# A change to a kernel

A Trainium2 kernel in raw Bass. Each change is traced through the code before it is run; then its result is given, and at the end why.

## The inputs

From the reference program:

~~~python
kernel_name = 'mk_gnn_ffn_d1_gnn_r64_172ed7'
~~~

The reference program's inputs, by name, type and shape:

~~~text
x: float32 [128, 768]
src: int32 [4096]
dst: int32 [4096]
L0_gnn_W1: float32 [768, 6144]
L0_gnn_a_src1: float32 [8, 768]
L0_gnn_a_dst1: float32 [8, 768]
L0_gnn_b1: float32 [6144]
L0_gnn_W2: float32 [6144, 768]
L0_gnn_a_src2: float32 [1, 768]
L0_gnn_a_dst2: float32 [1, 768]
L0_gnn_b2: float32 [768]
L0_ffn_Wg: float32 [768, 8]
L0_ffn_bg: float32 [8]
L0_ffn_W1: float32 [8, 768, 3072]
L0_ffn_b1: float32 [8, 3072]
L0_ffn_W2: float32 [8, 3072, 768]
L0_ffn_b2: float32 [8, 768]
L0_ffn_Wv: float32 [768]
L0_ffn_bv: float32 []
L0_ffn_Wm: float32 [768]
L0_ffn_bm: float32 []
L0_ffn_Wo: float32 [2, 768]
L0_ffn_bo: float32 [768]
L0_ffn_bk_scale: float32 []
~~~

## The kernel

This version passes the check below. Parts that the changes do not touch are left out, as marked.

~~~python
import concourse.bass as bass
from concourse import mybir
from contextlib import ExitStack
P = 128
N = 128
D = 768
HEADS = 8
EDGES = 4096
EXPERTS = 8
HID = 3072
KT = D // P
HB = D // 2
QU = HID // D
CAP = 64
ROUNDS = EXPERTS
RING = 9
SLOTS = 16
KEEP = 12
EPS = 1e-5
VMAX = 3.0
FCLAMP = 10.0
NEG = -1e30
FAR = 1e18
CL = 8
CH = N // CL
BACK = 32
CP = BACK + CH
GC = 4
CHUNK_SCALE = 2.3 ** -CL
GROUP = 4
SMALL = 11
GNN_HALVES = 2 * 2 * HEADS
ROUND_HALVES = 2 * 2 * QU
EARLY = 3
ATONCE = 6
WARM = (6, 4, 9, 13, 2, 9, 4, 6, 4, 4, 8, 20)
SLOT_OF = (12, 9, 10, 11, 13, 5, 6, 7, 14, 8, 0, 1, 2, 3, 4, 15)
UNITS = [("up", 0), ("up", 1), ("down", 0), ("up", 2), ("down", 1), ("up", 3), ("down", 2), ("down", 3)]
def gnn_moe_kernel(nc, x, src, dst, gw1, gas1, gad1, gb1, gw2, gas2, gad2, gb2,
                   wg, bg, w1, b1, w2, b2, wv, bv, wm, bm, wo, bo, bks, out):
    f32, f32r, bf16, i32 = mybir.dt.float32, mybir.dt.float32r, mybir.dt.bfloat16, mybir.dt.int32
    ALU, ACT = mybir.AluOpType, mybir.ActivationFunctionType
    AX = mybir.AxisListType.X
    V, S, G, T = nc.vector, nc.scalar, nc.gpsimd, nc.tensor
    ctx = ExitStack()
    with ctx:
        ctx.enter_context(nc.allow_non_contiguous_dma(reason="the gate's columns, 768 words each"))
        def sem(name):
            return ctx.enter_context(nc.semaphore(name))
        base = (nc.sbuf_base + 31) // 32 * 32
        ctx.enter_context(nc.sbuf_tensor("slab", [P, (nc.sbuf_usable_end - base - 64) // 4], f32))
        top = [base]
        def size(shape, dt):
            n = 2 if dt == bf16 else 4
            for s in shape[1:]:
                n *= s
            return (n + 31) // 32 * 32
        def place(name, shape, dt=f32):
            t = nc.alloc_sbuf_tensor_at(name, shape, dt, offset=top[0])
            top[0] += size(shape, dt)
            return t
        def region(tenants):
            first, end, got = top[0], top[0], []
            for tensors in tenants:
                top[0] = first
                got += [place(*t) for t in tensors]
                end = max(end, top[0])
            top[0] = end
            return got
        first_slot = top[0]
# ... lines 71 to 74 left out
        src_hot, dst_hot, early_rows, eluT = region([
            [("src_hot", [P, 8, P], bf16), ("dst_hot", [P, 8, P], bf16), ("early_rows", [1, 3, 2, D])],
            [("eluT", [P, HEADS * KT, P])]])
        slots = [nc.alloc_sbuf_tensor_at(f"slot{i}", [P, 3, D], f32, offset=first_slot + i * 3 * D * 4)
                 for i in range(SLOTS)]
        assert top[0] == first_slot + SLOTS * 3 * D * 4
        (rows, cf_w, cf_v, cf_t, cf_m, cf_mm, cf_s, cf_x, cf_n, cf_p, cf_b, cf_y, cf_th, cf_q, cf_r, cf_a,
         cf_d, cf_c, cf_g, cf_e, cf_f, cf_pre, cf_px, cf_sx) = region([
             [("rows", [1, 2, D])],
# ... lines 84 to 91 left out
            [("att2_rows", [P, 2, D]), ("gb2_rows", [P, 2, D])],
            [("wo_rows", [P, 2, D]), ("wv_rows", [P, 2, D])]])
        x1 = place("x1", [P, D])
        xc = place("xc", [P, D])
        xn = place("xn", [P, D])
        xT = place("xT", [P, KT, P])
        (att_e, att_p, att_T, elu_y, elu_e, spare, h2_sb, wide_i, wide, gathered, upper, biased, hidden, y_sb, place_now,
         place_T) = region([
             [("att_e", [P, GROUP, P]), ("att_p", [P, GROUP, P]), ("att_T", [P, GROUP, P]),
              ("elu_y", [P, 2, 3, P]), ("elu_e", [P, 2, 3, P])],
             [("spare", [P, 3, GROUP, P]), ("h2_sb", [P, D])],
             [("wide_i", [P, 2, P], i32), ("wide", [P, 2, P])],
             [("gathered", [P, KT, CAP]), ("upper", [P, 2, HB]), ("biased", [P, 3, 2, CAP]),
              ("hidden", [P, 2, 3, 2, CAP]), ("y_sb", [P, HB]), ("place_now", [P, CAP]),
              ("place_T", [P, P])]])
        counts = place("counts", [P, P])
        mask_bias = place("mask_bias", [P, P])
# ... lines 109 to 117 left out
        ones = place("ones", [P, P])
# ... lines 119 to 123 left out
        b1_T = place("b1_T", [P, EXPERTS + 1, QU * KT])
# ... lines 125 to 149 left out
        top16 = place("top16", [1, 16])
        keep = place("keep", [P, 1])
# ... lines 152 to 165 left out
        ps = ctx.enter_context(nc.psum_tensor("ps", [P, 8, 512], f32))
        def col(i, n=1):
            return small[:, i:i + n]
        SUM, MEAN, VAR, RSTD, MX, SS, RS = 0, 1, 2, 3, 4, 12, 20
        TOPP, VSUM, VSLOT, SCORE, VBASE, SMAX, IDX = 28, 29, 30, 31, 32, 33, 34
        gnn_in = [sem(f"gnn_in{i}") for i in range(RING)]
        moe_in = [sem(f"moe_in{i}") for i in range(ROUND_HALVES)]
        used = sem("used")
        x_based = sem("x_based")
        x_in, edges_in, small_in = sem("x_in"), sem("edges_in"), sem("small_in")
# ... lines 176 to 188 left out
        alpha_used = sem("alpha_used")
        att_scores, att_shift, att_exp = sem("att_scores"), sem("att_shift"), sem("att_exp")
        att_prob, att_turned, att_ready = sem("att_prob"), sem("att_turned"), sem("att_ready")
        agg_done, elu_in, elu_exp, elu_ready = sem("agg_done"), sem("elu_in"), sem("elu_exp"), sem("elu_ready")
# ... lines 193 to 196 left out
        score_ready, score_turned, thr_ready, thr_done = (sem("score_ready"), sem("score_turned"),
                                                          sem("thr_ready"), sem("thr_done"))
        upper_ready = sem("upper_ready")
        turned, biased_ready, gelu_done = sem("turned"), sem("biased_ready"), sem("gelu_done")
        y_ready, scattered = sem("y_ready"), sem("scattered")
        place_ready, place_turned, place_T_ready = (sem("place_ready"), sem("place_turned"),
                                                    sem("place_T_ready"))
# ... lines 204 to 207 left out
        v_ready, v_turned = sem("v_ready"), sem("v_turned")
        cf_init, cf_ready, cf_moved = sem("cf_init"), sem("cf_ready"), sem("cf_moved")
        final_ready, out_done = sem("final_ready"), sem("out_done")
        def used_in(r, pos):
            return GNN_HALVES + ROUND_HALVES * r + 2 * pos
        def half_unit(i):
            return slots[SLOT_OF[i]]
        def blocks(t):
            return t.rearrange("p (b c) -> p b c", b=2)
        block = ctx.enter_context(nc.Block())
        @block.sync
        def _(sp):
            def gnn_half(n):
                unit, half = n // 2, n % 2
                if unit < HEADS:
                    rows_ = gw1[half * 3 * P:(half + 1) * 3 * P, unit * D:(unit + 1) * D]
                    return rows_.rearrange("(k p) c -> p k c", p=P)
                at = (unit - HEADS) * D + half * 3 * P
                return gw2[at:at + 3 * P, :].rearrange("(p k) c -> p k c", p=P)
            sp.dma_start(x_sb[:, :], x).then_inc(x_in, 16)
            for n in range(GNN_HALVES):
                if n >= RING:
                    sp.wait_ge(used, n - RING + 1)
                sp.dma_start(slots[n % RING][:, :, :], gnn_half(n)).then_inc(gnn_in[n % RING], 16)
                if n == 0:
                    for j, vectors in enumerate((gas1, gad1)):
                        sp.dma_start(early_rows[0:1, :, j, :], vectors[0:EARLY, :].unsqueeze(0)).then_inc(early_in, 16)
            def load_round(r, e, first=False):
                for i in range(ROUND_HALVES):
                    kind, q = UNITS[i // 2]
                    half = i % 2
                    if kind == "up":
                        view = w1[e, half * 3 * P:(half + 1) * 3 * P, q * D:(q + 1) * D]
                        view = view.rearrange("(k p) c -> p k c", p=P)
                    else:
                        view = w2[e, q * D + half * 3 * P:q * D + (half + 1) * 3 * P, :]
                        view = view.rearrange("(p k) c -> p k c", p=P)
                    if first:
                        slot = SLOT_OF[i]
                        if slot < RING:
                            sp.wait_ge(used, GNN_HALVES - (GNN_HALVES - 1 - slot) % RING)
                        elif slot < RING + 3:
                            sp.wait_ge(alpha_used, HEADS)
                            sp.wait_ge(agg_done, 2 * HEADS)
                        elif slot == RING + 3:
                            sp.wait_ge(alpha_used, HEADS)
                        else:
                            sp.wait_ge(x_based, 1)
                            sp.wait_ge(used, 2 * HEADS + 2 * (2, 5, HEADS)[slot - RING - 4])
                    else:
                        sp.wait_ge(used, GNN_HALVES + ROUND_HALVES * (r - 1) + i + 1)
                    sp.dma_start(half_unit(i)[:, :, :], view).then_inc(moe_in[i], 16)
            load_round(0, 0, first=True)
            with sp.Fori(1, ROUNDS) as r:
                load_round(r, r)
            sp.wait_ge(route_ready, 1)
            rounds = sp.value_load(route[0:1, 0:1], min_val=ROUNDS, max_val=ROUNDS + 1)
            expert = sp.value_load(route[0:1, 1:2], min_val=0, max_val=EXPERTS - 1)
            with sp.If(rounds > ROUNDS):
                load_round(ROUNDS, expert)
            sp.end_ifs()
            sp.wait_ge(final_ready, 1)
            sp.dma_start(out, xc[:, :]).then_inc(out_done, 16)
            sp.wait_ge(out_done, 16)
        @block.gpsimd
        def _(pool):
# ... lines 274 to 282 left out
            def fetch(i, landed):
                for j in range(2):
                    pool.dma_start(places[i][:, j, :], pairs[i][j]).then_inc(landed, 16)
# ... lines 286 to 291 left out
            def spread_pair(i):
                if i >= EARLY:
                    pool.wait_ge(row_in, 32 * (max(i, HEADS - 1 if i >= ATONCE else ATONCE - 1) - EARLY + 1))
                if 2 <= i < HEADS:
                    pool.wait_ge(alpha_used, i - 1)
                target = att_rows[:, i % 2, :, :] if i < HEADS else targets[i - HEADS][:, :, :]
                n = 1 if i == HEADS + 1 else 2
# ... lines 299 to 325 left out
        def _(act):
# ... lines 327 to 341 left out
            def take_head(h):
                act.wait_ge(used, 2 * (h + 1))
                b = 2 * (h % 2)
                S.activation(blocks(h_sb[:, h, :]), ps[:, b:b + 2, 0:HB], ACT.Identity,
                             scale=col(RSTD)).then_inc(h_ready, 1)
            def exponents(a, n):
                act.wait_ge(att_shift, a + 1)
                S.activation(att_p[:, 0:n, :], att_e[:, 0:n, :], ACT.Exp).then_inc(att_exp, 1)
            def elu_exponent(k):
                act.wait_ge(elu_in, k + 1)
                S.activation(elu_e[:, k % 2, :, :], elu_e[:, k % 2, :, :], ACT.Exp).then_inc(elu_exp, 1)
            act.wait_ge(rstd_ready, 1)
            for h in range(3):
                take_head(h)
            act.wait_ge(bias_done, 1)
            S.copy(gb1_T[:, :, :].rearrange("p k g -> p (k g)"), ps[:, 4, 0:HEADS * KT])
            S.copy(b1_T[:, 0:EXPERTS, :].rearrange("p e (g k) -> p k (e g)", k=3),
# ... lines 359 to 370 left out
            for k in range(8, 16):
                elu_exponent(k)
            act.wait_ge(used, GNN_HALVES)
            S.copy(blocks(h2_sb[:, :]), ps[:, 0:2, 0:HB]).then_inc(h2_ready, 1)
            act.wait_ge(att_shift, 3)
            S.activation(att_p[:, 0, :], att_e[:, 0, :], ACT.Exp, bias=col(MX)).then_inc(att_exp, 1)
            act.wait_ge(xT_done, 4)
            S.copy(xT[:, 3:KT, :].rearrange("p k t -> p (k t)"), ps[:, 6, 0:HB]).then_inc(xT_second, 1)
            act.wait_ge(gate_in, 1)
            S.activation(prob[:, :], prob[:, :], ACT.Exp)
            S.activation(col(SCORE), logit[:, EXPERTS:EXPERTS + 1], ACT.Exp, scale=-1.0).then_inc(gate_exp, 1)
            S.preload_act_table(ACT.Gelu_apprx_tanh)
            act.wait_ge(hot_turned, 1)
            S.copy(hot_T[:, :], ps[0:EXPERTS, 7, 0:P]).then_inc(hot_T_ready, 1)
            def round_(r, first=False):
                def take_upper(q):
                    act.wait_ge(used, used_in(r, UNITS.index(("up", q)) + 1))
                    S.copy(upper[:, q % 2, :], ps[:, q % 2, 0:HB]).then_inc(upper_ready, 1)
                def gelu(q):
                    act.wait_ge(biased_ready, QU * r + q + 1)
                    S.activation(hidden[:, q % 2, :, :, :], biased[:, :, :, :],
                                 ACT.Gelu_apprx_tanh).then_inc(gelu_done, 1)
                if not first:
                    take_y(r)
                take_upper(0)
                act.wait_ge(place_turned, r + 1)
                S.copy(place_T[:, :], ps[:, 5, HB:512]).then_inc(place_T_ready, 1)
                gelu(0)
                for q in range(1, QU):
                    take_upper(q)
                    gelu(q)
            def take_y(n):
                act.wait_ge(used, used_in(n, 0))
                S.copy(y_sb[:, :], ps[:, 4, 0:HB]).then_inc(y_ready, 1)
            round_(0, first=True)
            act.wait_ge(spread, HEADS + 4)
            act.wait_ge(minus_ready, 1)
            S.activation(wo_rows[:, 0, :], wo_rows[:, 0, :], ACT.Identity, scale=bk_c[:, :])
            S.activation(wo_rows[:, 1, :], wo_rows[:, 1, :], ACT.Identity, scale=minus_bk[:, :])
            S.activation(wv_rows[:, 1, :], wv_rows[:, 1, :], ACT.Identity, scale=bk_c[:, :]).then_inc(rows_scaled, 1)
            act.wait_ge(route_ready, 1)
            rounds = act.value_load(route[0:1, 0:1], min_val=ROUNDS, max_val=ROUNDS + 1)
            with act.Fori(1, rounds) as r:
                round_(r)
            act.wait_ge(last_dot, 1)
            take_y(rounds)
        @block.vector
        def _(dve):
            steps = [0]
            def step(ins):
                steps[0] += 1
                ins.then_inc(dve_step, 1)
                dve.wait_ge(dve_step, steps[0])
# ... lines 424 to 435 left out
            def normalise(source, i):
                step(V.tensor_scalar(col(MEAN), col(SUM), 1.0 / D, None, ALU.mult))
                V.tensor_scalar(xc[:, :], source[:, :], col(MEAN), None, ALU.subtract).then_inc(xc_ready, 1)
                dve.wait_ge(xc_ready, i)
                step(V.tensor_tensor_reduce(out=xn[:, :], in0=xc[:, :], in1=xc[:, :], scale=1.0, scalar=0.0,
                                            op0=ALU.mult, op1=ALU.add, accum_out=col(SS)))
                V.tensor_scalar(col(VAR), col(SS), 1.0 / D, EPS, ALU.mult, ALU.add).then_inc(var_ready, 1)
            def take_xT(i):
                dve.wait_ge(xT_done, 2 * i - 1)
                V.tensor_copy(xT[:, 0:3, :].rearrange("p k t -> p (k t)"), ps[:, 5, 0:HB]).then_inc(xT_first, 1)
                if i == 1:
                    dve.wait_ge(xT_done, 2)
                    V.tensor_copy(xT[:, 3:KT, :].rearrange("p k t -> p (k t)"), ps[:, 6, 0:HB]).then_inc(xT_first, 1)
# ... lines 449 to 454 left out
            def hot_edges(c):
                if c:
                    dve.wait_ge(hot_used, c)
                for j, target in ((0, src_hot), (1, dst_hot)):
                    last = V.tensor_tensor(target[:, :, :], free_f[:, :].unsqueeze(1).to_broadcast([P, 8, P]),
                                           edges_f[:, j, 8 * c:8 * c + 8].unsqueeze(2).to_broadcast([P, 8, P]),
                                           ALU.is_equal)
                last.then_inc(hot_ready, 1)
            def take_counts():
                dve.wait_ge(hot_used, 4)
                V.tensor_copy(counts[:, :], ps[:, 7, 0:P])
                step(V.tensor_scalar(mask_bias[:, :], ps[:, 7, 0:P], 0.0, NEG, ALU.is_equal, ALU.mult))
            def head_alpha(h):
                dve.wait_ge(h_ready, h + 1)
                dve.wait_ge(spread, h + 1)
                for j in range(2):
                    dot = V.tensor_tensor_reduce(out=xc[:, :], in0=h_sb[:, h, :], in1=att_rows[:, h % 2, j, :],
                                                 scale=1.0, scalar=0.0, op0=ALU.mult, op1=ALU.add,
                                                 accum_out=alpha[:, j, h:h + 1])
                    if j == 0:
                        step(dot)
                dot.then_inc(alpha_used, 1)
                dve.wait_ge(alpha_used, h + 1)
            def attention(a, n, dst_alpha, turned_at):
                R = ps[:, 4, 0:n * P].rearrange("p (h s) -> p h s", h=n)
# ... lines 480 to 494 left out
            def elu(k):
                shape = [P, 3, P]
                y, e = elu_y[:, k % 2, :, :], elu_e[:, k % 2, :, :]
                dve.wait_ge(agg_done, k + 1)
                if k >= 2:
                    dve.wait_ge(elu_ready, k - 1)
                step(V.tensor_tensor(y, ps[:, 5 + k % 2, 0:HB].rearrange("p (j t) -> p j t", j=3),
                                     gb1_T[:, :, k].unsqueeze(2).to_broadcast(shape), ALU.add))
                V.tensor_scalar(e, y, 0.0, None, ALU.min).then_inc(elu_in, 1)
                step(V.tensor_scalar(y, y, 0.0, None, ALU.max))
                if k % 8:
                    elu_out(k - 1)
            def elu_out(k):
                dve.wait_ge(elu_exp, k + 1)
                V.scalar_tensor_tensor(out=eluT[:, 3 * k:3 * k + 3, :], in0=elu_e[:, k % 2, :, :], scalar=-1.0,
                                       in1=elu_y[:, k % 2, :, :], op0=ALU.add, op1=ALU.add).then_inc(elu_ready, 1)
# ... lines 511 to 612 left out
            step(V.tensor_scalar(col(SCORE), col(SCORE), 1.0, None, ALU.add))
            V.reciprocal(col(SCORE), col(SCORE)).then_inc(score_ready, 1)
            step(V.reciprocal(col(TOPP), col(SS)))
            V.tensor_scalar(hot_top[:, :], hot, col(TOPP), None, ALU.mult)
            V.tensor_scalar(place_top[:, :], slot_no[:, :, :].rearrange("p a j -> p (a j)"), rank[:, 0:1],
                            col(TOPP), ALU.is_equal, ALU.mult).then_inc(top_ready, 1)
            def take_gathered(r_done, bank):
                dve.wait_ge(gather_done, r_done)
                view = ps[:, bank, 0:HB].rearrange("p (k j) -> p k j", k=KT)
                V.tensor_copy(gathered[:, :, :], view).then_inc(gathered_ready, 1)
            take_gathered(1, 5)
            dve.wait_ge(score_turned, 1)
            step(V.tensor_copy(score_row[:, 0, :], ps[0:1, 4, 0:P]))
            step(V.max(top16[:, 0:8], score_row[:, 0, :]))
            step(V.match_replace(out=score_row[:, 1, :], in_to_replace=top16[:, 0:8],
                                 in_values=score_row[:, 0, :], imm_value=-1.0))
            V.max(top16[:, 8:16], score_row[:, 1, :]).then_inc(thr_ready, 1)
            dve.wait_ge(small_in, 16 * SMALL)
            V.tensor_scalar(minus_bk[:, :], bk_c[:, :], -1.0, None, ALU.mult).then_inc(minus_ready, 1)
# ... lines 632 to 636 left out
            step(V.reduce_sum(b1_T[:, EXPERTS, :], b1_over[:, :, :].rearrange("p e j -> p j e"), AX))
            def take_threshold():
                dve.wait_ge(thr_done, 1)
                step(V.tensor_scalar(keep[:, :], col(SCORE), ps[:, 2, HB:HB + 1], None, ALU.is_ge))
                V.tensor_scalar(own_step[:, :], step_mask[:, :], keep[:, :], None, ALU.mult)
            def round_(r, first=False):
                def add_bias(q):
                    dve.wait_ge(turned, QU * r + q + 1)
                    if not (first and q == 0):
                        dve.wait_ge(gelu_done, QU * r + q)
                    V.tensor_tensor(biased[:, :, :, :],
                                    ps[:, 2 + q % 2, 0:HB].rearrange("p (k b j) -> p k b j", k=3, b=2),
                                    b1_T[:, bass.ds(r, 1), q * KT:(q + 1) * KT]
                                    .rearrange("p o (b k) -> p k (o b)", b=2)
                                    .unsqueeze(3).to_broadcast([P, 3, 2, CAP]),
                                    ALU.add).then_inc(biased_ready, 1)
                add_bias(0)
                dve.wait_ge(place_turned, r + 1)
                V.tensor_scalar(place_top[:, :], slot_no[:, :, :].rearrange("p a j -> p (a j)"),
                                rank[:, bass.ds(r + 1, 1)], col(TOPP), ALU.is_equal, ALU.mult)
                V.tensor_scalar(place_now[:, :], slot_no[:, 0, :], rank[:, bass.ds(r + 1, 1)], None,
                                ALU.is_equal).then_inc(place_ready, 1)
                add_bias(1)
                add_bias(2)
                if first:
                    take_threshold()
                take_gathered(r + 2, 5)
                add_bias(3)
            round_(0, first=True)
            dve.wait_ge(route_ready, 1)
# ... lines 667 to 672 left out
                                   accum_out=col(VSUM)).then_inc(first_dot, 1)
            dve.wait_ge(first_dot, 1)
            V.tensor_scalar(col(VBASE), col(VSUM), bv_c[:, :], None, ALU.add)
            dve.wait_ge(used, used_in(rounds, 0))
            V.tensor_tensor_reduce(out=xc[:, 0:HB], in0=ps[:, 4, 0:HB], in1=wv_half[:, :], scale=1.0,
                                   scalar=0.0, op0=ALU.mult, op1=ALU.add, accum_out=col(VSLOT)).then_inc(last_dot, 1)
            dve.wait_ge(last_placed, 1)
# ... lines 680 to 760 left out
        def _(pe):
            def turn_x(i):
                pe.wait_ge(xc_ready, i)
                for half in range(2):
                    for k in range(3):
                        c = (3 * half + k) * P
                        last = T.transpose(ps[:, 5 + half, k * P:(k + 1) * P], xc[:, c:c + P], ident[:, :])
                    last.then_inc(xT_done, 1)
            def stay_warm(n, bank=7):
                for _ in range(n):
                    T.matmul(ps[:, bank, 0:P], ident[:, :], ident[:, :], start=True, stop=True)
# ... lines 772 to 775 left out
            def raw_ready(n):
                pe.wait_ge(gnn_in[n % RING], 16 * (n // RING + 1))
# ... lines 778 to 791 left out
            def scores(a, n, source):
                if a:
                    pe.wait_ge(att_ready, a)
                for h in range(n):
                    last = T.matmul(ps[:, 4, h * P:(h + 1) * P], source(h).to_broadcast([P, P]), ident[:, :],
                                    start=True, stop=True)
                last.then_inc(att_scores, 1)
            def turn_weights(a, n, first):
                pe.wait_ge(att_prob, a + 1)
                for h in range(n):
                    last = T.transpose(ps[:, 4, first + h * P:first + (h + 1) * P], att_p[:, h, :], ident[:, :])
                last.then_inc(att_turned, 1)
            def aggregate(k):
                h = k // 2
                pe.wait_ge(att_ready, h // GROUP + 1)
                if k >= 2:
                    pe.wait_ge(elu_in, k - 1)
                for j in range(3):
                    first = HB * (k % 2)
                    last = T.matmul(ps[:, 5 + k % 2, j * P:(j + 1) * P], h_sb[:, h, first + j:first + HB:3],
                                    att_T[:, h % GROUP, :], start=True, stop=True)
                last.then_inc(agg_done, 1)
            def head_down(h, halves=(0, 1)):
                for half in halves:
                    pe.wait_ge(elu_ready, 2 * h + half + 1)
                    n = 2 * (HEADS + h) + half
                    raw_ready(n)
                    for k in range(3):
                        for b in range(2):
                            last = T.matmul(ps[:, b, 0:HB], eluT[:, KT * h + 3 * half + k, :],
                                            slots[n % RING][:, k, b * HB:(b + 1) * HB],
                                            start=(h == 0 and half == 0 and k == 0),
                                            stop=(h == HEADS - 1 and half == 1 and k == 2))
                    last.then_inc(used, 1)
            def turn_biases():
                pe.wait_ge(small_in, 16 * SMALL)
                for k in range(3):
                    T.transpose(ps[:, 4, 16 * k:16 * (k + 1)], gb1_rows[:, k:HB:3], ident[0:16, 0:16])
                for k in range(3):
                    last = T.transpose(ps[:, 4, 192 + 64 * k:256 + 64 * k], b1_rows[:, k:HB:3], ident[0:64, 0:64])
                last.then_inc(bias_done, 1)
            def count_edges(c):
                pe.wait_ge(hot_ready, c + 1)
                for j in range(8):
                    last = T.matmul(ps[:, 7, 0:P], dst_hot[:, j, :], src_hot[:, j, :],
                                    start=(c == 0 and j == 0), stop=False)
                if c == 3:
                    last = T.matmul(ps[:, 7, 0:P], ident_b[:, :], ident_b[:, :], start=False, stop=True)
                last.then_inc(hot_used, 1)
# ... lines 841 to 913 left out
            T.matmul(ps[:, 7, 16:24], later[:, :], hot, start=True, stop=True)
            T.matmul(ps[:, 7, 24:32], ones[:, :], hot, start=True, stop=True).then_inc(rank_done, 1)
            stay_warm(WARM[8], 0)
            def gather(bank):
                for k in range(KT):
                    last = T.matmul(ps[:, bank, k * CAP:(k + 1) * CAP], xn[:, k * P:(k + 1) * P],
                                    place_now[:, :], start=True, stop=True)
                last.then_inc(gather_done, 1)
# ... lines 922 to 924 left out
            pe.wait_ge(score_ready, 1)
            T.matmul(ps[0:1, 4, 0:P], col(SCORE), ident[:, :], start=True, stop=True).then_inc(score_turned, 1)
            stay_warm(WARM[9], 0)
            def first_ffn():
                pe.wait_ge(hot_T_ready, 1)
                for b in range(2):
                    T.matmul(ps[:, 6 + b, 0:HB], hot_T[:, :], b2_sb[:, b * HB:(b + 1) * HB],
                             start=True, stop=True)
            def round_(r, first=False):
                def stream(pos, stationary, bank, first_k, last_k, halves=(0, 1)):
                    for half in halves:
                        i = 2 * pos + half
                        pe.wait_ge(moe_in[i], 16 * (r + 1))
                        for k in range(3):
                            for b in range(2):
                                last = T.matmul(ps[b * CAP:(b + 1) * CAP, bank, 0:HB], stationary(half, k),
                                                half_unit(i)[:, k, b * HB:(b + 1) * HB],
                                                start=(first_k and half == 0 and k == 0),
                                                stop=(last_k and half == 1 and k == 2))
                        last.then_inc(used, 1)
                def turn_upper(q):
                    pe.wait_ge(upper_ready, QU * r + q + 1)
                    for k in range(3):
                        last = T.transpose(ps[:, 2 + q % 2, k * P:(k + 1) * P], upper[:, q % 2, k:HB:3],
                                           ident[:, :])
                    last.then_inc(turned, 1)
                def up(q, halves=(0, 1)):
                    stream(UNITS.index(("up", q)), lambda half, k: gathered[:, 3 * half + k, :], q % 2, True, True,
                           halves)
                def down(q, halves=(0, 1)):
                    if 0 in halves:
                        pe.wait_ge(gelu_done, QU * r + q + 1)
                    stream(UNITS.index(("down", q)), lambda half, k: hidden[:, q % 2, k, half, :], 4, q == 0,
                           q == QU - 1, halves)
                pe.wait_ge(gathered_ready, r + 1)
                up(0, (0,))
                if first:
                    pe.wait_ge(top_ready, 1)
                    T.matmul(ps[0:EXPERTS, 7, 0:P], hot_top[:, :], ident[:, :], start=True,
                             stop=True).then_inc(hot_turned, 1)
                else:
                    scatter(r)
                up(0, (1,))
                if first:
                    first_ffn()
                up(1, (0,))
                if first:
                    pe.wait_ge(thr_ready, 1)
                T.transpose(ps[:, 5, HB:512], place_top[:, :], ident[:, :]).then_inc(place_turned, 1)
                turn_upper(0)
                up(1, (1,))
                down(0, (0,))
                turn_upper(1)
                down(0, (1,))
                up(2)
                down(1, (0,))
                turn_upper(2)
                down(1, (1,))
                up(3)
                if first:
                    pe.wait_ge(place_T_ready, 1)
                    pe.wait_ge(biased_ready, 3)
                    T.matmul(ps[:, 2, HB:HB + 1], ones[0:1, :], top16[0:1, KEEP - 1:KEEP], start=True,
                             stop=True).then_inc(thr_done, 1)
                pe.wait_ge(place_ready, r + 2)
                pe.wait_ge(place_T_ready, r + 1)
                gather(5)
                down(2, (0,))
                turn_upper(3)
                down(2, (1,))
                down(3)
            def scatter(n):
                pe.wait_ge(y_ready, n)
                for b in range(2):
                    last = T.matmul(ps[:, 6 + b, 0:HB], place_T[b * CAP:(b + 1) * CAP, :],
                                    y_sb[b * CAP:(b + 1) * CAP, :], start=False, stop=True,
                                    skip_group_check=True)
                last.then_inc(scattered, 1)
# ... lines 1003 to 1034 left out
_SHAPES = {
# ... lines 1036 to 1043 left out
def kernel(**inputs):
# ... lines 1045 to 1050 left out
    for name, shape in _SHAPES.items():
        a = _np.ascontiguousarray(inputs[name]).reshape(shape)
        arrays[f"in_{name}"] = a
        args.append(nc.dram_tensor(f"in_{name}", shape, _mybir.dt.from_np(a.dtype), kind="ExternalInput").ap())
    out = nc.dram_tensor("out", (N, D), _mybir.dt.float32, kind="ExternalOutput").ap()
# ... lines 1056 to 1059 left out
~~~

## The check

Each version is built for the chip and then run in the instruction-level simulator with its race detector on. The run must end, and the outputs must be finite and agree with the reference within bounds. A version can fail by a data race, a semaphore race, a deadlock, NaN or inf, wrong values, a read of memory that it has not written, or a refusal by the build. The simulator fills memory that was never written with NaN and refuses most reads of bytes that still belong to an earlier tile.

## Change 1, to the kernel above

~~~diff
--- before.py
+++ after.py
@@ -15,6 +15,7 @@
 ROUNDS = EXPERTS
 RING = 9
 SLOTS = 16
+MOE_BYTES = SLOTS * 3 * D * 4
 KEEP = 12
 EPS = 1e-5
 VMAX = 3.0
@@ -30,12 +31,14 @@
 GROUP = 4
 SMALL = 11
 GNN_HALVES = 2 * 2 * HEADS
-ROUND_HALVES = 2 * 2 * QU
+WIDE = HID // 2
+BANK = 512
+CHUNKS = KT
+DOWN = 2 * QU
+LOADS = CHUNKS + DOWN
 EARLY = 3
 ATONCE = 6
 WARM = (6, 4, 9, 13, 2, 9, 4, 6, 4, 4, 8, 20)
-SLOT_OF = (12, 9, 10, 11, 13, 5, 6, 7, 14, 8, 0, 1, 2, 3, 4, 15)
-UNITS = [("up", 0), ("up", 1), ("down", 0), ("up", 2), ("down", 1), ("up", 3), ("down", 2), ("down", 3)]
 def gnn_moe_kernel(nc, x, src, dst, gw1, gas1, gad1, gb1, gw2, gas2, gad2, gb2,
                    wg, bg, w1, b1, w2, b2, wv, bv, wm, bm, wo, bo, bks, out):
     f32, f32r, bf16, i32 = mybir.dt.float32, mybir.dt.float32r, mybir.dt.bfloat16, mybir.dt.int32
@@ -75,9 +78,17 @@
         src_hot, dst_hot, early_rows, eluT = region([
             [("src_hot", [P, 8, P], bf16), ("dst_hot", [P, 8, P], bf16), ("early_rows", [1, 3, 2, D])],
             [("eluT", [P, HEADS * KT, P])]])
-        slots = [nc.alloc_sbuf_tensor_at(f"slot{i}", [P, 3, D], f32, offset=first_slot + i * 3 * D * 4)
-                 for i in range(SLOTS)]
-        assert top[0] == first_slot + SLOTS * 3 * D * 4
+        slot = 3 * D * 4
+        slots = [nc.alloc_sbuf_tensor_at(f"slot{i}", [P, 3, D], f32, offset=first_slot + i * slot)
+                 for i in range(RING)]
+        at_h, at_att, at_x, at_elu = RING * slot, RING * slot + HEADS * D * 4, 13 * slot, 13 * slot + D * 4
+        chunk_at = (at_att, at_h, at_h + HID * 4, 5 * slot, 5 * slot + HID * 4, 5 * slot + 2 * HID * 4)
+        lower_at = (at_x, at_elu + 2 * D * 4, 0, slot, 2 * slot, 3 * slot, 4 * slot, at_elu + 5 * D * 4)
+        chunks = [nc.alloc_sbuf_tensor_at(f"chunk{i}", [P, HID], f32, offset=first_slot + at)
+                  for i, at in enumerate(chunk_at)]
+        lowers = [nc.alloc_sbuf_tensor_at(f"lower{i}", [P, 3, D], f32, offset=first_slot + at)
+                  for i, at in enumerate(lower_at)]
+        assert top[0] == first_slot + MOE_BYTES
         (rows, cf_w, cf_v, cf_t, cf_m, cf_mm, cf_s, cf_x, cf_n, cf_p, cf_b, cf_y, cf_th, cf_q, cf_r, cf_a,
          cf_d, cf_c, cf_g, cf_e, cf_f, cf_pre, cf_px, cf_sx) = region([
              [("rows", [1, 2, D])],
@@ -92,17 +103,16 @@
             [("att2_rows", [P, 2, D]), ("gb2_rows", [P, 2, D])],
             [("wo_rows", [P, 2, D]), ("wv_rows", [P, 2, D])]])
         x1 = place("x1", [P, D])
-        xc = place("xc", [P, D])
+        xc, xT, upper = region([[("xc", [P, D]), ("xT", [P, KT, P])], [("upper", [P, WIDE])]])
         xn = place("xn", [P, D])
-        xT = place("xT", [P, KT, P])
-        (att_e, att_p, att_T, elu_y, elu_e, spare, h2_sb, wide_i, wide, gathered, upper, biased, hidden, y_sb, place_now,
+        (att_e, att_p, att_T, elu_y, elu_e, spare, h2_sb, wide_i, wide, gathered, biased, hidden, y_sb, place_now,
          place_T) = region([
              [("att_e", [P, GROUP, P]), ("att_p", [P, GROUP, P]), ("att_T", [P, GROUP, P]),
               ("elu_y", [P, 2, 3, P]), ("elu_e", [P, 2, 3, P])],
              [("spare", [P, 3, GROUP, P]), ("h2_sb", [P, D])],
              [("wide_i", [P, 2, P], i32), ("wide", [P, 2, P])],
-             [("gathered", [P, KT, CAP]), ("upper", [P, 2, HB]), ("biased", [P, 3, 2, CAP]),
-              ("hidden", [P, 2, 3, 2, CAP]), ("y_sb", [P, HB]), ("place_now", [P, CAP]),
+             [("gathered", [P, KT, CAP]), ("biased", [P, 2, 3, 2, CAP]),
+              ("hidden", [P, QU, 3, 2, CAP]), ("y_sb", [P, HB]), ("place_now", [P, CAP]),
               ("place_T", [P, P])]])
         counts = place("counts", [P, P])
         mask_bias = place("mask_bias", [P, P])
@@ -169,7 +179,8 @@
         SUM, MEAN, VAR, RSTD, MX, SS, RS = 0, 1, 2, 3, 4, 12, 20
         TOPP, VSUM, VSLOT, SCORE, VBASE, SMAX, IDX = 28, 29, 30, 31, 32, 33, 34
         gnn_in = [sem(f"gnn_in{i}") for i in range(RING)]
-        moe_in = [sem(f"moe_in{i}") for i in range(ROUND_HALVES)]
+        moe_in = [sem(f"moe_in{i}") for i in range(LOADS)]
+        up_done = sem("up_done")
         used = sem("used")
         x_based = sem("x_based")
         x_in, edges_in, small_in = sem("x_in"), sem("edges_in"), sem("small_in")
@@ -208,10 +219,8 @@
         v_ready, v_turned = sem("v_ready"), sem("v_turned")
         cf_init, cf_ready, cf_moved = sem("cf_init"), sem("cf_ready"), sem("cf_moved")
         final_ready, out_done = sem("final_ready"), sem("out_done")
-        def used_in(r, pos):
-            return GNN_HALVES + ROUND_HALVES * r + 2 * pos
-        def half_unit(i):
-            return slots[SLOT_OF[i]]
+        def used_after(r):
+            return GNN_HALVES + LOADS * r
         def blocks(t):
             return t.rearrange("p (b c) -> p b c", b=2)
         block = ctx.enter_context(nc.Block())
@@ -232,31 +241,36 @@
                 if n == 0:
                     for j, vectors in enumerate((gas1, gad1)):
                         sp.dma_start(early_rows[0:1, :, j, :], vectors[0:EARLY, :].unsqueeze(0)).then_inc(early_in, 16)
+            def room(i):
+                if i == 0:
+                    sp.wait_ge(alpha_used, HEADS)
+                elif i in (1, 2):
+                    sp.wait_ge(alpha_used, HEADS)
+                    sp.wait_ge(agg_done, 2 * HEADS)
+                elif i < CHUNKS:
+                    sp.wait_ge(used, 22 + i)
+                elif i == CHUNKS:
+                    sp.wait_ge(x_based, 1)
+                    sp.wait_ge(used, 2 * HEADS + 4)
+                elif i == CHUNKS + 1:
+                    sp.wait_ge(used, 2 * HEADS + 10)
+                elif i < LOADS - 1:
+                    sp.wait_ge(used, 28 + i - CHUNKS - 2)
+                else:
+                    sp.wait_ge(used, GNN_HALVES)
             def load_round(r, e, first=False):
-                for i in range(ROUND_HALVES):
-                    kind, q = UNITS[i // 2]
-                    half = i % 2
-                    if kind == "up":
-                        view = w1[e, half * 3 * P:(half + 1) * 3 * P, q * D:(q + 1) * D]
-                        view = view.rearrange("(k p) c -> p k c", p=P)
+                for i in range(LOADS):
+                    if first:
+                        room(i)
                     else:
-                        view = w2[e, q * D + half * 3 * P:q * D + (half + 1) * 3 * P, :]
-                        view = view.rearrange("(p k) c -> p k c", p=P)
-                    if first:
-                        slot = SLOT_OF[i]
-                        if slot < RING:
-                            sp.wait_ge(used, GNN_HALVES - (GNN_HALVES - 1 - slot) % RING)
-                        elif slot < RING + 3:
-                            sp.wait_ge(alpha_used, HEADS)
-                            sp.wait_ge(agg_done, 2 * HEADS)
-                        elif slot == RING + 3:
-                            sp.wait_ge(alpha_used, HEADS)
-                        else:
-                            sp.wait_ge(x_based, 1)
-                            sp.wait_ge(used, 2 * HEADS + 2 * (2, 5, HEADS)[slot - RING - 4])
+                        sp.wait_ge(used, used_after(r - 1) + i + 1)
+                    if i < CHUNKS:
+                        sp.dma_start(chunks[i][:, :], w1[e, i * P:(i + 1) * P, :]).then_inc(moe_in[i], 16)
                     else:
-                        sp.wait_ge(used, GNN_HALVES + ROUND_HALVES * (r - 1) + i + 1)
-                    sp.dma_start(half_unit(i)[:, :, :], view).then_inc(moe_in[i], 16)
+                        u, b = (i - CHUNKS) // 2, (i - CHUNKS) % 2
+                        at = b * WIDE + u * HB
+                        view = w2[e, at:at + HB, :].rearrange("(p k) c -> p k c", p=P)
+                        sp.dma_start(lowers[i - CHUNKS][:, :, :], view).then_inc(moe_in[i], 16)
             load_round(0, 0, first=True)
             with sp.Fori(1, ROUNDS) as r:
                 load_round(r, r)
@@ -383,24 +397,23 @@
             act.wait_ge(hot_turned, 1)
             S.copy(hot_T[:, :], ps[0:EXPERTS, 7, 0:P]).then_inc(hot_T_ready, 1)
             def round_(r, first=False):
-                def take_upper(q):
-                    act.wait_ge(used, used_in(r, UNITS.index(("up", q)) + 1))
-                    S.copy(upper[:, q % 2, :], ps[:, q % 2, 0:HB]).then_inc(upper_ready, 1)
+                def take_upper(s):
+                    act.wait_ge(up_done, 3 * r + s + 1)
+                    S.copy(upper[:, s * BANK:(s + 1) * BANK], ps[:, s, 0:BANK]).then_inc(upper_ready, 1)
                 def gelu(q):
                     act.wait_ge(biased_ready, QU * r + q + 1)
-                    S.activation(hidden[:, q % 2, :, :, :], biased[:, :, :, :],
+                    S.activation(hidden[:, q, :, :, :], biased[:, q % 2, :, :, :],
                                  ACT.Gelu_apprx_tanh).then_inc(gelu_done, 1)
                 if not first:
                     take_y(r)
-                take_upper(0)
                 act.wait_ge(place_turned, r + 1)
                 S.copy(place_T[:, :], ps[:, 5, HB:512]).then_inc(place_T_ready, 1)
-                gelu(0)
-                for q in range(1, QU):
-                    take_upper(q)
+                for s in range(3):
+                    take_upper(s)
+                for q in range(QU):
                     gelu(q)
             def take_y(n):
-                act.wait_ge(used, used_in(n, 0))
+                act.wait_ge(used, used_after(n))
                 S.copy(y_sb[:, :], ps[:, 4, 0:HB]).then_inc(y_ready, 1)
             round_(0, first=True)
             act.wait_ge(spread, HEADS + 4)
@@ -637,30 +650,30 @@
             step(V.reduce_sum(b1_T[:, EXPERTS, :], b1_over[:, :, :].rearrange("p e j -> p j e"), AX))
             def take_threshold():
                 dve.wait_ge(thr_done, 1)
-                step(V.tensor_scalar(keep[:, :], col(SCORE), ps[:, 2, HB:HB + 1], None, ALU.is_ge))
+                step(V.tensor_scalar(keep[:, :], col(SCORE), ps[:, 3, HB:HB + 1], None, ALU.is_ge))
                 V.tensor_scalar(own_step[:, :], step_mask[:, :], keep[:, :], None, ALU.mult)
             def round_(r, first=False):
                 def add_bias(q):
                     dve.wait_ge(turned, QU * r + q + 1)
-                    if not (first and q == 0):
-                        dve.wait_ge(gelu_done, QU * r + q)
-                    V.tensor_tensor(biased[:, :, :, :],
-                                    ps[:, 2 + q % 2, 0:HB].rearrange("p (k b j) -> p k b j", k=3, b=2),
-                                    b1_T[:, bass.ds(r, 1), q * KT:(q + 1) * KT]
-                                    .rearrange("p o (b k) -> p k (o b)", b=2)
+                    if not (first and q < 2):
+                        dve.wait_ge(gelu_done, QU * r + q - 1)
+                    V.tensor_tensor(biased[:, q % 2, :, :, :],
+                                    ps[:, q, 0:HB].rearrange("p (k b j) -> p k b j", k=3, b=2),
+                                    b1_T[:, bass.ds(r, 1), :]
+                                    .rearrange("p o (b q k) -> p q k (o b)", b=2, q=QU)[:, q]
                                     .unsqueeze(3).to_broadcast([P, 3, 2, CAP]),
                                     ALU.add).then_inc(biased_ready, 1)
-                add_bias(0)
                 dve.wait_ge(place_turned, r + 1)
                 V.tensor_scalar(place_top[:, :], slot_no[:, :, :].rearrange("p a j -> p (a j)"),
                                 rank[:, bass.ds(r + 1, 1)], col(TOPP), ALU.is_equal, ALU.mult)
                 V.tensor_scalar(place_now[:, :], slot_no[:, 0, :], rank[:, bass.ds(r + 1, 1)], None,
                                 ALU.is_equal).then_inc(place_ready, 1)
+                add_bias(0)
                 add_bias(1)
+                take_gathered(r + 2, 5)
                 add_bias(2)
                 if first:
                     take_threshold()
-                take_gathered(r + 2, 5)
                 add_bias(3)
             round_(0, first=True)
             dve.wait_ge(route_ready, 1)
@@ -673,7 +686,7 @@
                                    accum_out=col(VSUM)).then_inc(first_dot, 1)
             dve.wait_ge(first_dot, 1)
             V.tensor_scalar(col(VBASE), col(VSUM), bv_c[:, :], None, ALU.add)
-            dve.wait_ge(used, used_in(rounds, 0))
+            dve.wait_ge(used, used_after(rounds))
             V.tensor_tensor_reduce(out=xc[:, 0:HB], in0=ps[:, 4, 0:HB], in1=wv_half[:, :], scale=1.0,
                                    scalar=0.0, op0=ALU.mult, op1=ALU.add, accum_out=col(VSLOT)).then_inc(last_dot, 1)
             dve.wait_ge(last_placed, 1)
@@ -931,67 +944,68 @@
                     T.matmul(ps[:, 6 + b, 0:HB], hot_T[:, :], b2_sb[:, b * HB:(b + 1) * HB],
                              start=True, stop=True)
             def round_(r, first=False):
-                def stream(pos, stationary, bank, first_k, last_k, halves=(0, 1)):
-                    for half in halves:
-                        i = 2 * pos + half
-                        pe.wait_ge(moe_in[i], 16 * (r + 1))
-                        for k in range(3):
-                            for b in range(2):
-                                last = T.matmul(ps[b * CAP:(b + 1) * CAP, bank, 0:HB], stationary(half, k),
-                                                half_unit(i)[:, k, b * HB:(b + 1) * HB],
-                                                start=(first_k and half == 0 and k == 0),
-                                                stop=(last_k and half == 1 and k == 2))
+                def up(k):
+                    pe.wait_ge(moe_in[k], 16 * (r + 1))
+                    for s in range(3):
+                        for b in range(2):
+                            at = b * WIDE + s * BANK
+                            last = T.matmul(ps[b * CAP:(b + 1) * CAP, s, 0:BANK], gathered[:, k, :],
+                                            chunks[k][:, at:at + BANK], start=(k == 0), stop=(k == KT - 1))
+                        if k == KT - 1 and s < 2:
+                            last.then_inc(up_done, 1)
+                    if k == KT - 1:
+                        last.then_inc(up_done, 1)
+                    else:
                         last.then_inc(used, 1)
                 def turn_upper(q):
-                    pe.wait_ge(upper_ready, QU * r + q + 1)
+                    pe.wait_ge(upper_ready, 3 * r + min(q + 1, 3))
                     for k in range(3):
-                        last = T.transpose(ps[:, 2 + q % 2, k * P:(k + 1) * P], upper[:, q % 2, k:HB:3],
+                        last = T.transpose(ps[:, q, k * P:(k + 1) * P], upper[:, q * HB + k:(q + 1) * HB:3],
                                            ident[:, :])
+                        if q == 0 and k == 0:
+                            last.then_inc(used, 1)
                     last.then_inc(turned, 1)
-                def up(q, halves=(0, 1)):
-                    stream(UNITS.index(("up", q)), lambda half, k: gathered[:, 3 * half + k, :], q % 2, True, True,
-                           halves)
-                def down(q, halves=(0, 1)):
-                    if 0 in halves:
-                        pe.wait_ge(gelu_done, QU * r + q + 1)
-                    stream(UNITS.index(("down", q)), lambda half, k: hidden[:, q % 2, k, half, :], 4, q == 0,
-                           q == QU - 1, halves)
+                def down(q):
+                    pe.wait_ge(gelu_done, QU * r + q + 1)
+                    for b in range(2):
+                        i = 2 * q + b
+                        pe.wait_ge(moe_in[CHUNKS + i], 16 * (r + 1))
+                        for k in range(3):
+                            for c in range(2):
+                                last = T.matmul(ps[c * CAP:(c + 1) * CAP, 4, 0:HB], hidden[:, q, k, b, :],
+                                                lowers[i][:, k, c * HB:(c + 1) * HB],
+                                                start=(i == 0 and k == 0), stop=(i == DOWN - 1 and k == 2))
+                        last.then_inc(used, 1)
                 pe.wait_ge(gathered_ready, r + 1)
-                up(0, (0,))
+                up(0)
                 if first:
                     pe.wait_ge(top_ready, 1)
                     T.matmul(ps[0:EXPERTS, 7, 0:P], hot_top[:, :], ident[:, :], start=True,
                              stop=True).then_inc(hot_turned, 1)
                 else:
                     scatter(r)
-                up(0, (1,))
+                up(1)
                 if first:
                     first_ffn()
-                up(1, (0,))
+                up(2)
                 if first:
                     pe.wait_ge(thr_ready, 1)
                 T.transpose(ps[:, 5, HB:512], place_top[:, :], ident[:, :]).then_inc(place_turned, 1)
+                for k in range(3, KT):
+                    up(k)
                 turn_upper(0)
-                up(1, (1,))
-                down(0, (0,))
                 turn_upper(1)
-                down(0, (1,))
-                up(2)
-                down(1, (0,))
-                turn_upper(2)
-                down(1, (1,))
-                up(3)
-                if first:
-                    pe.wait_ge(place_T_ready, 1)
-                    pe.wait_ge(biased_ready, 3)
-                    T.matmul(ps[:, 2, HB:HB + 1], ones[0:1, :], top16[0:1, KEEP - 1:KEEP], start=True,
-                             stop=True).then_inc(thr_done, 1)
                 pe.wait_ge(place_ready, r + 2)
                 pe.wait_ge(place_T_ready, r + 1)
                 gather(5)
-                down(2, (0,))
+                down(0)
+                turn_upper(2)
+                down(1)
                 turn_upper(3)
-                down(2, (1,))
+                if first:
+                    T.matmul(ps[:, 3, HB:HB + 1], ones[0:1, :], top16[0:1, KEEP - 1:KEEP], start=True,
+                             stop=True).then_inc(thr_done, 1)
+                down(2)
                 down(3)
             def scatter(n):
                 pe.wait_ge(y_ready, n)
~~~

### Trace

1. Hunks, in order.
   - Constants: `MOE_BYTES`, `WIDE`=1536, `BANK`=512, `CHUNKS`=6, `DOWN`=8, `LOADS`=14. `SLOT_OF` and `UNITS` go.
   - The slab becomes 9 ring slots plus 6 `chunks` and 8 `lowers` at byte offsets.
   - `upper` [P,1536] now shares bytes with `xc` and `xT`. `biased` doubles and `hidden` holds four quarters.
   - `moe_in` has 14 entries, `up_done` is new, and `used_after` replaces `used_in`.
   - SP gets `room` and new loads. ACT gets three bank copies and new gelu buffers.
   - DVE gets a new order, bank `q` for the bias and bank 3 for the threshold.
   - PE runs `up(k)` into banks 0-2, `turn_upper(q)` into bank q, and `down(q)` into bank 4.

2. Slab addresses. A slot is 9216 bytes. `at_h`=82944, `at_att`=107520, `at_x`=119808, `at_elu`=122880. Chunks 0 to 5 start at 107520, 82944, 95232, 46080, 58368 and 70656, each 12288 long. Lowers 0 and 1 start at 119808 and 129024, lowers 2 to 6 at 0 to 36864, and lower 7 at 138240, each 9216 long. These tile 0 to 147456 without overlap. The declarations of `h_sb`, `att_rows` and `x_sb` are left out; the offset names match their sizes (24576, 12288, 3072).

3. Does `room` free each range? The last ring loads are n=23..26 in slots 5..8 and n=27..31 in slots 0..4.
   - Chunk 3 covers 46080 to 58368, slots 5 and part of 6. It needs `used` 25, and 22+3=25. Chunk 4 reaches slot 7 and waits 26. Chunk 5 reaches slot 8 and waits 27.
   - Chunk 0 lies on `att_rows`, whose printed reader `head_alpha` is covered by `alpha_used` 8. Chunks 1 and 2 lie on `h_sb` and also wait `agg_done` 16.
   - Lower 0 covers `x_sb` and 6144 bytes of `eluT`, 12 rows, heads 0 and 1: `x_based` and `used` 20. Lower 1 ends at elu row 30, heads through 4: 26. Lowers 2 to 6 wait 28 to 32. Lower 7 waits 32. All close.

4. Does `used` count 14 per round? `up(0)` to `up(4)` add five, the first transpose of `turn_upper(0)` adds the sixth, and `down` adds eight. The last `up` puts `up_done` on s=0, 1 and 2. The sixth count stands for chunk 5: the transpose follows those matmuls, and the Trainium skill states under TensorE that MATMULs start and complete in program order. SP's `used_after(r - 1) + i + 1` gives 33 for chunk 0 of round 1, 38 for chunk 5 and 39 for lower 0, matching. Each `moe_in[i]` carries one load at a time and is awaited at `16 * (r + 1)`.

5. Mathematics. Partition `b*64+j` of `upper` holds hidden column `b*1536+c`. The transpose of `upper[:, q*384+k:(q+1)*384:3]` puts hidden unit `b*1536+q*384+3p+k` on partition p. The lower view starts at `b*WIDE+u*HB` with `(p k)`, the same row. `b1_T` is filled as `(g k)` with eight groups of 384, and g=4b+q, so the split `(b q k)` is right. After `[:, q]` the shape is [P,3,2], broadcast to [P,3,2,64]. The largest moving slice is `at`=1536+1024 to 3072, within `HID`, and 512 columns fill exactly one bank.

6. Accumulation flags. Do the two `start=(k == 0)` matmuls in one bank destroy each other? b=0 writes partitions 0-63 and b=1 writes 64-127. The Trainium skill states, under PSUM, that a clear covers the bank on the quadrants written, so they are independent. The `down` groups split the same way in bank 4.

7. Banks 0 to 2 hold both `up` results and transposes. `turn_upper(0)` waits `upper_ready` 3r+1, after ACT copied bank 0. q=1 needs columns 384-767 and waits 2; q=2 needs 768-1151 and waits 3; q=3 needs up to 1535 and waits 3, writing bank 3. Meanwhile ACT copies other banks. Before the next round's `up(0)`, `down(3)` has waited gelu 4r+4, which followed `biased_ready` 4r+4, so DVE has left banks 0-3.

8. Threshold in bank 3. The removed `biased_ready` wait guarded bank 2. Now the matmul follows `turn_upper(3)`. In the first round DVE runs `add_bias(2)` on bank 2, then waits `thr_done`, then reads bank 3, and only then `add_bias(3)`. No DVE read overlaps the write. `top16` is covered by the earlier `thr_ready` wait. `start=True` clears bits, not the transposed data.

9. `biased` parity. Round 0: q=2 waits gelu 1, q=3 waits 2. Round r: q=0 waits 4r-1, the previous q=2; q=1 waits 4r. Each is the prior reader of that half. `hidden` is rewritten only after new `up_done` values, which follow the old `down` reads on PE.

10. Deadlock. PE passes `up(2)`, transposes place_top, runs the remaining ups and turns 0 and 1. DVE gives `place_ready` before `add_bias(0)`; ACT gives `place_T_ready` before `take_upper`. Then gather runs, `down(0)` needs gelu 1, turn 2, `down(1)` needs gelu 2, turn 3, threshold. `add_bias(2)` needs turned 3 and gelu 1. In a middle round ACT's `take_y(r)` needs only `used_after(r)`, reached by the previous `down(3)`. SP needs counts from the previous round only. No cycle appears.

11. `upper` over `xc` and `xT`: can a live value be destroyed? ACT first writes after `up_done` 1, later than earlier PE reads of `xT` and `xc`, and `gathered_ready` follows DVE's earlier `xc` work. The printed late write `out=xc[:, 0:HB]` follows `used_after(rounds)`. The first dot's operands are left out; if it writes `xc` after the last `add_bias(3)`, that wait on `turned` covers all reads of `upper`. No printed line reads old `xc` or `xT` in between.

12. The scratch region. The MoE tenant is 13056 bytes against the first tenant's 12288, so it grows 768; the xc/xT/upper region stays 6144. The growth is small and the full total cannot be formed. `biased` now lies on part of `wide`; `gathered` already overlapped it and DVE writes it earlier. `place_now` moves off `elu_e` bytes.

13. Bank 5: the place_top transpose follows `gathered_ready`, and `gather(5)` follows `place_T_ready`, so neither races DVE or ACT. `gathered` is rewritten after `gather_done`, behind every `up` read.

14. Forecast: a pass. The riskiest new access is `upper` laid over `xc` and `xT`, closed in the printed lines by `up_done` before the first write and `turned` after the last read; left-out readers are the residual risk.

Verdict before the run: it passes the check (chance of passing: 80 in 100).

### Result

The version passed the check. It also gave the right result on a Trainium2 chip.

## Why change 1 passed

A near version deadlocked:

~~~text
DeadlockException: Deadlock detected!
simulate(): machine quiescent with 41 timeline(s) still parked — deadlock:
  core 0 I-2036: parked on SemWait { wait: SyncWait { sync_type: semaphore, id: 178, ant_name: Some("y_ready"), wait_mode: sem_ge_reg, wait_value: None, wait_reg: Some("PE_PE___fori_2018_i_snap_2021") }, receive_overhead_ns: 29 }
  core 0 I-2243: parked on SemWait { wait: SyncWait { sync_type: semaphore, id: 96, ant_name: Some("barrier_Pool_Activation_PE_DVE_SP_gather"), wait_mode: sem_ge_imm, wait_value: Some(4), wait_reg: None }, receive_overhead_ns: 8 }
[cut]
~~~

From that version to this one:

~~~diff
--- before.py
+++ after.py
@@ -963,4 +963,6 @@
                         last = T.transpose(ps[:, q, k * P:(k + 1) * P], upper[:, q * HB + k:(q + 1) * HB:3],
                                            ident[:, :])
+                        if q == 0 and k == 0:
+                            last.then_inc(used, 1)
                     last.then_inc(turned, 1)
                 def down(q):
~~~

The tightest spot is the count of `used`. `used_after(r)` returns `GNN_HALVES + LOADS * r`, so 14 increments per round are assumed. `up(0)` to `up(4)` give five and the `down` calls give eight. `up(5)` sends its increments to `up_done`, so the remaining one comes only from `if q == 0 and k == 0: last.then_inc(used, 1)` in `turn_upper`. It can stand for chunk 5, because the Trainium skill's TensorE page says MATMULs start and complete in program order.

The near version lacks those two lines, so each round adds 13. `used` is 45 after round 0. In round 1 `up(0)` raises it to 46 before `scatter(1)`, so `take_y(1)`, which waits for 46, still passes. Round 1 ends at 58. In round 2 `up(0)` reaches 59, while `take_y(2)` waits for 60. ACT therefore never gives the second `y_ready`, and PE waits in `scatter(2)`. The message names `y_ready` parked in a PE loop with a register wait value; the round number 2 comes from the count, not from the message.

The deciding rule comes from the code: the increments actually issued per round must equal `LOADS`. In this version `down(3)` of the previous round brings the count to 60 in time.

The trace in hindsight. The forecast was right. Step 4 decided it: it counted five ups, one transpose and eight downs, and matched 33, 38 and 39 against `used_after`. Step 10 then showed that `take_y(r)` needs only what the previous `down(3)` supplies, a condition that the near version misses by one in round 1 (45 of 46), where `up(0)` makes it up, and by two in round 2 (58 of 60), where `up(0)` makes up only one. Steps 2, 3 and 11 rested partly on left-out lines: the declarations of `h_sb`, `att_rows` and `x_sb`, and the operands of the first dot. The pass shows no fault from the overlay of `upper` on `xc` and `xT`, nor from the growth of 768 bytes in step 12, for which no total could be formed.

To carry over. When a change reroutes one increment of a counting semaphore to another semaphore, recount the increments per loop round against the constant in the waits, and run at least two loop rounds: a shortfall of one can be hidden in the first by an increment that the next round issues early.
